# A change to a kernel

A Trainium2 kernel in raw Bass. Each change is traced through the code before it is run; then its result is given, and at the end why.

## The inputs

The reference program's inputs, by name, type and shape:

~~~text
x: float32 [4, 512, 512]
fside_BxS2xS2_0: float32 [4, 512, 512]
ctx_1024: float32 [4, 512, 256]
g_xattn: float32 [1]
g_ffn: float32 [1]
L0_ffn_gate_kernel: float32 [512, 8]
L0_ffn_wi_0: float32 [8, 512, 512]
L0_ffn_wi_1: float32 [8, 512, 512]
L0_ffn_wo: float32 [8, 512, 512]
~~~

## The kernel

This version passes the check below. Parts that the changes do not touch are left out, as marked.

~~~python
import concourse.bass as bass
from concourse import mybir
from concourse.alu_op_type import AluOpType as ALU
from contextlib import ExitStack
F32, BF16, F16 = mybir.dt.float32, mybir.dt.bfloat16, mybir.dt.float16
I32, U32 = mybir.dt.int32, mybir.dt.uint32
ACT = mybir.ActivationFunctionType
AX = mybir.AxisListType
P = 128
B, T, D = 4, 512, 512
I = 256
E, M, TOPK = 8, 512, 2
TJ = T // P
DC, IC, MC = D // P, I // P, M // P
NT = B * TJ
SLOT_TILES = B * T * TOPK // P + E - 1
IDX_COLS = SLOT_TILES + 3
ROW = D + E
EPS_Q, QMAX, EPS_LN = 1e-6, 127.0, 1e-5
MAGIC = 1.5 * 2.0 ** 23
KC = 3 * DC
KW = KC * M
LAST_LOWS = 6
RING = 4
SPLIT_SCALE = 2.0 ** 8
H_TOP = 2.0 ** 12
def program(nc, x, guw, dw, g_xattn, g_ffn, gate_kernel, wi_0, wi_1, wo, out):
    rows = nc.dram_tensor("token_rows", [B * T, ROW], F32, kind="Internal").ap()
# ... lines 29 to 36 left out
    with ctx:
        def sb(name, shape, dt):
            return ctx.enter_context(nc.sbuf_tensor(name, shape, dt))
        def pb(name):
            return ctx.enter_context(nc.psum_tensor(name, [P, 512], F32))
        experts = sb("experts", [P, E, KC, 2, M], F16)
        flat = experts[:].rearrange("p e k h n -> p (e k h n)").bitcast(F32)
        LATE = 3
        cursor = [(E - LATE) * KW]
        def early(words):
            at = cursor[0]
            cursor[0] += words
            assert cursor[0] <= E * KW
            return flat[:, at:at + words]
        X1 = early(TJ * D).rearrange("p (j d) -> p j d", d=D)
        W1 = early(TJ * D).rearrange("p (r d) -> p r d", d=D)
# ... lines 53 to 55 left out
        FREED = (cursor[0] - (E - LATE) * KW) // M
        XR = early(TJ * D).rearrange("p (j d) -> p j d", d=D)
        t2_words = early(8 * I)
        T2 = t2_words.rearrange("p (k i) -> p k i", i=I)
        XN2 = t2_words.rearrange("p (j d) -> p j d", d=D)
        A = early(TJ * I).rearrange("p (j i) -> p j i", i=I)
        W2 = early(TJ * I).rearrange("p (r i) -> p r i", i=I)
# ... lines 63 to 66 left out
        REGION = 3328
        region = sb("region", [P, REGION], F32)
        def part(at, words):
            assert at + words <= REGION
            return region[:, at:at + words]
        s1_row = part(0, D)
# ... lines 73 to 75 left out
        OT = part(1792, 2 * D).rearrange("p (s d) -> p s d", s=2)
# ... lines 77 to 80 left out
        RT = 8 * P + NT * IDX_COLS
# ... lines 82 to 86 left out
        G = part(0, 2 * ROW).rearrange("p (s c) -> p s c", s=2)
        YS = part(2 * ROW, D)
# ... lines 89 to 91 left out
        XT = ring[:, 0, :].bitcast(F16).rearrange("p (h c s) -> p h c s", h=2, c=DC)
        HT = ring[:, 1, :].bitcast(F16).rearrange("p (h c s) -> p h c s", h=2, c=MC)
        SIL, HH = ring[:, 2, :], ring[:, 3, :]
# ... lines 95 to 134 left out
        TV = [pb(f"TV{k}") for k in range(2)]
        TA = [pb(f"TA{k}") for k in range(2)]
        RB = [pb(f"RB{k}") for k in range(2)]
        AC = [pb(f"AC{k}") for k in range(2)]
        counts = dict(
            x1_in=(1, 0), w1_in=(1, 0), w2_in=(0, 1), xr_in=(0, 1), x_out_done=(0, 1), rows_done=(0, 1),
            var1_ready=(1, 0), sd1_ready=(1, 0), norm1_ready=(1, 0), xn1_ready=(TJ, 0),
            var2_ready=(0, 1), sd2_ready=(0, 1), norm2_ready=(0, 1), xn2_ready=(0, TJ),
            tv_full=(2 * DC, 2 * IC), tv_free=(2 * DC, 2 * IC),
            ta_full=(2 * DC, 2 * IC + TJ), ta_free=(2 * DC, 2 * IC + TJ), ac_full=(TJ, TJ), ac_free=(TJ, TJ),
            ratio1_ready=(1, 0), root1_ready=(1, 0), smooth1_ready=(1, 0),
            ratio2_ready=(0, 1), root2_ready=(0, 1), smooth2_ready=(0, 1),
            s1_row_full=(1, 0), s1_row_ready=(1, 0), inv1_full=(1, 0), rows2_full=(0, 1), s2_row_ready=(0, 1),
            w1_scaled=(TJ, 0), w2_scaled=(0, TJ), qx_ready=(1, 0), qw1_ready=(1, 0), qa_ready=(0, 1), qw2_ready=(0, 1),
            magic1_ready=(8, 0), magic2_ready=(0, 8), scale1_full=(1, 0), scale1_ready=(1, 0),
            scale2_full=(0, 1), scale2_ready=(0, 1), silu_ready=(TJ, 0), a_ready=(TJ, 0),
            x2_ready=(0, TJ), logits_full=(0, 1), logits_sb=(0, 1), logits_t_full=(0, 1),
            high_ready=(KC, 0), low_ready=(KC, 0),
        )
        names = """ident_zero consts_ready gates_in gate_in experts_split tanh_ready w_out_done v_chain v_passed pe_passed
            exp_ready diff_ready cw_row_ready mask_ready counts_full onehot_ready
            onehot_u_ready spare_full onehot_used slots_ready p_chain p_passed
            weight_taken xT_full xT_high xT_low h0_full h1_full sil_ready hh_ready
            h_scaled hT_full hT_high hT_low y_full ys_ready ys_free cw_ready scattered""".split()
        S = {n: ctx.enter_context(nc.semaphore(n)) for n in list(counts) + names}
        gathered = [ctx.enter_context(nc.semaphore(f"gathered{s}")) for s in range(2)]
        chunk_in = [ctx.enter_context(nc.semaphore(f"chunk_in{k}")) for k in range(RING)]
        block = ctx.enter_context(nc.Block())
        DMA_UNIT = {n: 16 for n in ("x1_in", "w1_in", "w2_in", "xr_in", "x_out_done", "rows_done")}
        class Values:
            def __init__(self):
                self.step, self.past = None, 0
            def enter(self, step, past):
                self.step, self.past = step, past
            def at(self, name, n):
                first, second = counts[name]
                unit = DMA_UNIT.get(name, 1)
                if self.past == 0:
                    return unit * n
                if self.past == B:
                    return unit * (first + (B - 1) * (first + second) + n)
                return self.step * (unit * (first + second)) + unit * (first + n)
        def steps(engine, body, values):
            values.enter(None, 0)
            body(0, None)
            with engine.Fori(0, B - 1) as b:
                values.enter(b, 1)
                body(b + 1, b)
            values.enter(None, B)
            body(None, B - 1)
        def cols(ap, n):
            return ap.unsqueeze(2).to_broadcast([P, ap.shape[1], n])
        expert_chunk = [[expert_v[k // DC][:, :, k % DC, :]] for k in range(KC)]
        @block.sync
        def _(sp):
            def chunk(e, k):
                sp.dma_start(ring[:, k % RING, :],
                             expert_v[k // DC][bass.ds(e, 1), :, k % DC, :].rearrange("a p n -> (a p) n")
                             ).then_inc(chunk_in[k % RING], 16)
            for k in range(RING):
                chunk(0, k)
            for k in range(RING, KC):
                sp.wait_ge(S["low_ready"], k - RING + 1)
                chunk(0, k)
            with sp.Fori(1, E) as e:
                for k in range(KC):
                    sp.wait_ge(S["low_ready"], e * KC + k - RING + 1)
                    chunk(e, k)
# ... lines 203 to 208 left out
        def low_part(engine, e, k, compute=nc.gpsimd):
            engine.wait_ge(S["high_ready"], e * KC + k + 1)
            at = experts[:, bass.ds(e, 1), k, :, :].rearrange("p a h n -> p (a h) n")
            compute.tensor_tensor(at[:, 1, :], ring[:, k % RING, :], at[:, 0, :],
                                  ALU.subtract).then_inc(S["low_ready"], 1)
        def split_turns(emit, engine, e, chunks, done=0):
            done, chunks = [done], done + chunks
            def some(n):
                for _ in range(min(n, chunks - done[0])):
                    emit(engine, e + done[0] // KC, done[0] % KC)
                    done[0] += 1
            return some
        def split_share(first, second):
            if second is None:
                return 0, 2 * KC
            return (B + 1, FREED) if first is None else (first + 1, KC)
        @block.vector
        def _(dve):
            V = nc.vector
            values = Values()
            chain = [0, 0]
            CHAIN = (12, 16)
            counts["v_chain"] = CHAIN
            def link(ins):
                chain[0] += 1
                ins.then_inc(S["v_chain"], 1)
                dve.wait_ge(S["v_chain"], values.at("v_chain", chain[0]))
            def gap():
                dve.sem_inc(S["v_passed"], 1)
            dve.sem_inc(S["tv_free"], 2)
            dve.sem_inc(S["ac_free"], 2)
            def body(first, second):
                chain[0] = 0
                at = values.at
                two = second is not None
                one = first is not None
                ac = [0]
                def statistics(h, tile_of, ready):
                    gap()
                    for j in range(TJ):
                        last = V.bn_stats(bst[:, h, j, :], tile_of(j))
                    link(last)
                    gap()
                    for j in range(TJ):
                        last = V.bn_aggr(mv[:, h, j, :], bst[:, h, j, :])
                    link(last)
                    V.tensor_scalar(var_eps[:, h, :], mv[:, h, :, 1], EPS_LN, None, ALU.add).then_inc(S[ready], 1)
                def normaliser(h, sd_ready, ready):
                    dve.wait_ge(S[sd_ready], at(sd_ready, 1))
                    link(V.reciprocal(rstd[:, h, :], sd[:, h, :]))
                    V.scalar_tensor_tensor(shift[:, h, :], mv[:, h, :, 0], -1.0, rstd[:, h, :],
                                           ALU.mult, ALU.mult).then_inc(S[ready], 1)
                def column_maxima(h, which, n):
                    for c in range(n):
                        dve.wait_ge(S["tv_full"], at("tv_full", tv[0] + 1))
                        V.tensor_reduce(amax[:, h, which, c:c + 1], TV[tv[0] % 2][:], axis=AX.X,
                                        op=ALU.max, apply_absolute_value=True).then_inc(S["tv_free"], 1)
                        tv[0] += 1
                def smoothing_ratio(h, n, ready):
                    dve.wait_ge(S["tv_free"], 2 + at("tv_free", tv[0]))
                    link(V.tensor_scalar(amax_c[:, h, :, 0:n], amax[:, h, :, 0:n], EPS_Q, None, ALU.max))
                    link(V.reciprocal(amax_r[:, h, 0:n], amax_c[:, h, 0, 0:n]))
                    V.tensor_tensor(ratio[:, h, 0:n], amax_c[:, h, 1, 0:n], amax_r[:, h, 0:n],
                                    ALU.mult).then_inc(S[ready], 1)
                def smoothing(h, n, root_ready, ready):
                    dve.wait_ge(S[root_ready], at(root_ready, 1))
                    link(V.tensor_scalar(smooth[:, h, 0, 0:n], smooth[:, h, 0, 0:n], EPS_Q, None, ALU.max))
                    V.reciprocal(smooth[:, h, 1, 0:n], smooth[:, h, 0, 0:n]).then_inc(S[ready], 1)
                def row_scales(h, which, tiles, ready):
                    link(V.tensor_reduce(rowmax[:, h, which, :], tiles, axis=AX.X, op=ALU.max,
                                         apply_absolute_value=True))
                    link(V.tensor_scalar(qscale[:, h, which, :], rowmax[:, h, which, :], EPS_Q, 1.0 / QMAX,
                                         ALU.max, ALU.mult))
                    V.reciprocal(qinv[:, h, which, :], qscale[:, h, which, :]).then_inc(S[ready], 1)
                tv = [0]
                if one:
                    dve.wait_ge(S["x1_in"], at("x1_in", 1))
                    statistics(0, lambda j: X1[:, j, :], "var1_ready")
                if two:
                    column_maxima(1, 1, IC)
                    column_maxima(1, 0, IC)
                    smoothing_ratio(1, IC, "ratio2_ready")
                if one:
                    normaliser(0, "sd1_ready", "norm1_ready")
                    column_maxima(0, 0, DC)
                if two:
                    smoothing(1, IC, "root2_ready", "smooth2_ready")
                    dve.wait_ge(S["s2_row_ready"], at("s2_row_ready", 1))
                    for j in range(TJ):
                        last = V.tensor_tensor(T2[:, 4 + j, :], A[:, j, :], RB[1][:, I:2 * I], ALU.mult)
                    link(last)
                    row_scales(1, 1, T2[:, 4:8, :], "qa_ready")
                if one:
                    column_maxima(0, 1, DC)
                    smoothing_ratio(0, DC, "ratio1_ready")
                if two:
                    dve.wait_ge(S["w2_scaled"], at("w2_scaled", TJ))
                    row_scales(1, 0, T2[:, 0:4, :], "qw2_ready")
                if one:
                    smoothing(0, DC, "root1_ready", "smooth1_ready")
                    dve.wait_ge(S["inv1_full"], at("inv1_full", 1))
                    for j in range(TJ):
                        last = V.tensor_tensor(T1[:, 4 + j, :], X1[:, j, :], RB[0][:], ALU.mult)
                    link(last)
                    row_scales(0, 1, T1[:, 4:8, :], "qx_ready")
                if two:
                    dve.wait_ge(S["scale2_ready"], at("scale2_ready", 1))
                    for j in range(TJ):
                        dve.wait_ge(S["ac_full"], at("ac_full", ac[0] + 1))
                        if j >= 2:
                            dve.wait_ge(S["x2_ready"], at("x2_ready", j - 1))
                        V.scalar_tensor_tensor(OT[:, j % 2, :], AC[j % 2][:], qscale[:, 1, 1, j:j + 1],
                                               w2_scale_row, ALU.mult, ALU.mult).then_inc(S["ac_free"], 1)
                        ac[0] += 1
                if one:
                    dve.wait_ge(S["w1_scaled"], at("w1_scaled", TJ))
                    row_scales(0, 0, T1[:, 0:4, :], "qw1_ready")
                if two:
                    dve.wait_ge(S["x2_ready"], at("x2_ready", TJ))
                    statistics(1, lambda j: XR[:, j, :], "var2_ready")
                if one:
                    dve.wait_ge(S["scale1_ready"], at("scale1_ready", 1))
                    for j in range(TJ):
                        dve.wait_ge(S["ac_full"], at("ac_full", ac[0] + 1))
                        V.scalar_tensor_tensor(T1[:, j, :], AC[j % 2][:], qscale[:, 0, 1, j:j + 1],
                                               w1_scale_row, ALU.mult, ALU.mult).then_inc(S["ac_free"], 1)
                        ac[0] += 1
                if two:
                    normaliser(1, "sd2_ready", "norm2_ready")
                    dve.wait_ge(S["logits_t_full"], at("logits_t_full", 1))
                    link(V.tensor_copy(logits[:].rearrange("p j e -> p (j e)"), AC[1][:, 0:TJ * E]))
                    gap()
                    for j in range(TJ):
# ... lines 342 to 346 left out
                    link(last)
                    V.tensor_copy(top[:, bass.ds(second * TJ, TJ), :], row_top[:])
                    link(V.tensor_copy(choice[:, bass.ds(second * TJ, TJ), :], row_top_i[:, :, 0:2]))
                want = (CHAIN[0] if one else 0) + (CHAIN[1] if two else 0)
                assert chain[0] <= want, chain[0]
                if chain[0] < want:
                    dve.sem_inc(S["v_chain"], want - chain[0])
            dve.wait_ge(S["consts_ready"], 1)
            steps(dve, body, values)
            dve.wait_ge(S["ac_free"], 2 + TJ * 2 * B)
            base = sum(CHAIN) * B
            chain[0] = 0
            def link(ins):
                chain[0] += 1
                ins.then_inc(S["v_chain"], 1)
                dve.wait_ge(S["v_chain"], base + chain[0])
            oh = [rt[k].rearrange("p e n -> p (e n)").rearrange("p (n e) -> p n e", e=E) for k in range(2)]
            diff, prob1, prob2, den = (tm[:, k, 0:NT] for k in (1, 2, 3, 4))
# ... lines 365 to 458 left out
            def take_weights(at, s, turn):
                dve.wait_ge(gathered[s], turn * 16)
                V.tensor_tensor(cwm, G[:, s, D:ROW], slot_onehot[:, bass.ds(at, 1), :].rearrange("p a e -> p (a e)"),
                                ALU.mult).then_inc(S["weight_taken"], 1)
# ... lines 463 to 480 left out
                V.tensor_scalar(hcap, hmax, 1e-30, 1.0 / H_TOP, ALU.max, ALU.mult).then_inc(S["v_chain"], 1)
# ... lines 482 to 485 left out
            def output(n):
                dve.wait_ge(S["y_full"], n)
                dve.wait_ge(S["ys_free"], n)
                V.tensor_scalar(YS, RB[0][:], cwy, None, ALU.mult).then_inc(S["ys_ready"], 1)
# ... lines 490 to 517 left out
        def _(act):
            C = nc.scalar
            values = Values()
            def load(dst, src, row, sem):
                act.dma_start(dst, src[bass.ds(row, 1)].rearrange("a p j d -> (a p) j d")).then_inc(S[sem], 16)
# ... lines 523 to 525 left out
            act.dma_start(gates[:, 1:2], g_ffn.unsqueeze(0).to_broadcast([P, 1])).then_inc(S["gates_in"], 16)
            act.dma_start(gate_sb[:], gate_kernel.rearrange("(c p) e -> p c e", p=P)).then_inc(S["gate_in"], 16)
            load(W2, dw_v, 0, "w2_in")
            load(XR, x_v, 0, "xr_in")
            act.sem_inc(S["ta_free"], 2)
            act.wait_ge(S["gates_in"], 32)
            C.activation(tanh_g[:], gates[:], ACT.Tanh).then_inc(S["tanh_ready"], 1)
            act.wait_ge(S["tanh_ready"], 1)
            def body(first, second):
                at = values.at
                one, two = first is not None, second is not None
                ta = [0]
                high = split_turns(high_part, act, *split_share(first, second))
                def evacuate(dst, bias):
                    act.wait_ge(S["ta_full"], at("ta_full", ta[0] + 1))
                    bank = TA[ta[0] % 2][:]
                    if len(dst.shape) == 3:
                        bank = bank.rearrange("p (c t) -> p c t", c=dst.shape[1])
                    C.activation(dst, bank, ACT.Copy, bias=bias).then_inc(S["ta_free"], 1)
                    ta[0] += 1
                def deviations(h, wait, ready):
                    act.wait_ge(S[wait], at(wait, 1))
                    C.activation(sd[:, h, :], var_eps[:, h, :], ACT.Sqrt).then_inc(S[ready], 1)
                def smooth_root(h, n, wait, ready):
                    act.wait_ge(S[wait], at(wait, 1))
                    C.activation(smooth[:, h, 0, 0:n], ratio[:, h, 0:n], ACT.Sqrt).then_inc(S[ready], 1)
                def normalise(h, wait, src, dst, ready):
                    act.wait_ge(S[wait], at(wait, 1))
                    for j in range(TJ):
                        C.activation(dst[:, j, :], src[:, j, :], ACT.Identity, bias=shift[:, h, j:j + 1],
                                     scale=rstd[:, h, j:j + 1]).then_inc(S[ready], 1)
                def round_rows(h, which, tiles, wait, ready):
                    act.wait_ge(S[wait], at(wait, 1))
                    for j in range(TJ):
                        C.activation(tiles[:, j, :], tiles[:, j, :], ACT.Copy, bias=MAGIC,
                                     scale=qinv[:, h, which, j:j + 1]).then_inc(S[ready], 1)
                if one:
                    deviations(0, "var1_ready", "sd1_ready")
                if two:
                    smooth_root(1, IC, "ratio2_ready", "root2_ready")
                high(2)
                if one:
                    normalise(0, "norm1_ready", X1, X1, "xn1_ready")
                if two:
                    act.wait_ge(S["rows2_full"], at("rows2_full", 1))
                    C.activation(s2_row, RB[1][:, 0:I], ACT.Copy).then_inc(S["s2_row_ready"], 1)
                    round_rows(1, 1, T2[:, 4:8, :], "qa_ready", "magic2_ready")
                    for c in range(IC):
                        evacuate(aqT[:, c, :], -MAGIC)
                high(3)
                if one:
                    smooth_root(0, DC, "ratio1_ready", "root1_ready")
                    act.wait_ge(S["s1_row_full"], at("s1_row_full", 1))
                    C.activation(s1_row, RB[0][:], ACT.Copy).then_inc(S["s1_row_ready"], 1)
                if two:
                    round_rows(1, 0, T2[:, 0:4, :], "qw2_ready", "magic2_ready")
                    load(W2, dw_v, (second + 1) % B, "w2_in")
                    for c in range(IC):
                        evacuate(w2qT[:, c, :], -MAGIC)
                    act.wait_ge(S["scale2_full"], at("scale2_full", 1))
                    C.activation(w2_scale_row, RB[1][:], ACT.Copy,
                                 scale=tanh_g[:, 0:1]).then_inc(S["scale2_ready"], 1)
                high(2)
                if one:
                    round_rows(0, 1, T1[:, 4:8, :], "qx_ready", "magic1_ready")
                    load(X1, x_v, (first + 1) % B, "x1_in")
                    for c in range(DC):
                        evacuate(xqT[:, c, :], -MAGIC)
                high(2)
                if one:
                    round_rows(0, 0, T1[:, 0:4, :], "qw1_ready", "magic1_ready")
                    load(W1, guw_v, (first + 1) % B, "w1_in")
                    for c in range(DC):
                        evacuate(w1qT[:, c, :], -MAGIC)
                    act.wait_ge(S["scale1_full"], at("scale1_full", 1))
                    C.activation(w1_scale_row, RB[0][:], ACT.Copy).then_inc(S["scale1_ready"], 1)
                if two:
                    deviations(1, "var2_ready", "sd2_ready")
                    act.dma_start(out_v[:, bass.ds(second * TJ, TJ), :], XR).then_inc(S["x_out_done"], 16)
                    normalise(1, "norm2_ready", XR, XN2, "xn2_ready")
                if one:
                    for j in range(TJ):
                        act.wait_ge(S["ac_free"], 2 + at("ac_free", (TJ if two else 0) + j + 1))
                        C.activation(T1[:, 4 + j, 0:I], T1[:, j, 0:I], ACT.Silu).then_inc(S["silu_ready"], 1)
                if two:
                    act.wait_ge(S["xn2_ready"], at("xn2_ready", TJ))
                    act.dma_start(rows_v[:, bass.ds(second * TJ, TJ), 0:D], XN2).then_inc(S["rows_done"], 16)
                    for j in range(TJ):
                        evacuate(xn2T[:, :, j * P:(j + 1) * P], 0.0)
                    act.wait_ge(S["logits_full"], at("logits_full", 1))
                    C.activation(logits_e[0:E, :], AC[0][0:E, :], ACT.Copy).then_inc(S["logits_sb"], 1)
                if not one:
                    act.wait_ge(S["x1_in"], 16 * (B + 1))
                    act.wait_ge(S["w1_in"], 16 * (B + 1))
                high(3 * KC)
                if two:
                    act.wait_ge(S["x_out_done"], at("x_out_done", 1))
                    load(XR, x_v, (second + 1) % B, "xr_in")
                    act.wait_ge(S["rows_done"], at("rows_done", 1))
            steps(act, body, values)
            act.wait_ge(S["diff_ready"], 1)
# ... lines 627 to 635 left out
            def x_high(at):
                act.wait_ge(S["xT_full"], at + 1)
                C.activation(XT[:, 0].rearrange("p c s -> p (c s)"), TV[0][:], ACT.Copy,
                             scale=SPLIT_SCALE).then_inc(S["xT_high"], 1)
            def silu(at):
                act.wait_ge(S["h0_full"], at + 1)
                C.activation(SIL, AC[0][:], ACT.Silu, scale=SPLIT_SCALE ** -2).then_inc(S["sil_ready"], 1)
            def h_high(at):
                act.wait_ge(S["hT_full"], at + 1)
                C.activation(HT[:, 0].rearrange("p c s -> p (c s)"), TV[1][:], ACT.Copy).then_inc(S["hT_high"], 1)
# ... lines 646 to 657 left out
        def _(pe):
            T_ = nc.tensor
            values = Values()
            pe.wait_ge(S["consts_ready"], 1)
            pe.wait_ge(S["gate_in"], 16)
            def body(first, second):
                at = values.at
                one, two = first is not None, second is not None
                tv, ta, ac = [0], [0], [0]
                def transposes(k, banks, full, free, tiles):
                    pe.wait_ge(S[free], 1 + at(free, k[0]))
                    for n, t in enumerate(tiles):
                        last = T_.transpose(banks[k[0] % 2][:, n * P:(n + 1) * P], t, ident[:])
                    last.then_inc(S[full], 1)
                    k[0] += 1
                def to_vector(tiles):
                    transposes(tv, TV, "tv_full", "tv_free", tiles)
                def to_scalar(tiles):
                    transposes(ta, TA, "ta_full", "ta_free", tiles)
                def chunks(tiles, n):
                    return [[tiles[:, j, c * P:(c + 1) * P] for j in range(TJ)] for c in range(n)]
                def spread(bank, at_col, col, n):
                    for c in range(n):
                        last = T_.matmul(bank[:, at_col + c * P:at_col + (c + 1) * P],
                                         col[:, c:c + 1].to_broadcast([P, P]), ident[:], start=True, stop=True)
                    return last
                def product(aT, wT, n):
                    for j in range(TJ):
                        pe.wait_ge(S["ac_free"], 1 + at("ac_free", ac[0]))
                        for c in range(n):
                            last = T_.matmul(AC[j % 2][:], aT[:, c, j * P:(j + 1) * P], wT[:, c, :],
                                             start=(c == 0), stop=(c == n - 1))
                        last.then_inc(S["ac_full"], 1)
                        ac[0] += 1
                if two:
                    pe.wait_ge(S["a_ready"], at("a_ready", 0))
                    for tiles in chunks(A, IC):
                        to_vector(tiles)
                    pe.wait_ge(S["w2_in"], at("w2_in", 1))
                    for tiles in chunks(W2, IC):
                        to_vector(tiles)
                if one:
                    pe.wait_ge(S["w1_in"], at("w1_in", 1))
                    for tiles in chunks(W1, DC):
                        to_vector(tiles)
                if two:
                    pe.wait_ge(S["smooth2_ready"], at("smooth2_ready", 1))
                    spread(RB[1], 0, smooth[:, 1, 0, :], IC)
                    spread(RB[1], I, smooth[:, 1, 1, :], IC).then_inc(S["rows2_full"], 1)
                if one:
                    pe.wait_ge(S["xn1_ready"], at("xn1_ready", TJ))
                    for tiles in chunks(X1, DC):
                        to_vector(tiles)
                if two:
                    pe.wait_ge(S["magic2_ready"], at("magic2_ready", TJ))
                    for tiles in chunks(T2[:, 4:8, :], IC):
                        to_scalar(tiles)
                if one:
                    pe.wait_ge(S["smooth1_ready"], at("smooth1_ready", 1))
                    spread(RB[0], 0, smooth[:, 0, 0, :], DC).then_inc(S["s1_row_full"], 1)
                    pe.wait_ge(S["s1_row_ready"], at("s1_row_ready", 1))
                    spread(RB[0], 0, smooth[:, 0, 1, :], DC).then_inc(S["inv1_full"], 1)
                if two:
                    pe.wait_ge(S["magic2_ready"], at("magic2_ready", 8))
                    for tiles in chunks(T2[:, 0:4, :], IC):
                        to_scalar(tiles)
                    spread(RB[1], 0, qscale[:, 1, 0, :], TJ).then_inc(S["scale2_full"], 1)
                    pe.wait_ge(S["ta_free"], 2 + at("ta_free", ta[0]))
                    product(aqT, w2qT, IC)
                if one:
                    pe.wait_ge(S["magic1_ready"], at("magic1_ready", TJ))
                    for tiles in chunks(T1[:, 4:8, :], DC):
                        to_scalar(tiles)
                    pe.wait_ge(S["magic1_ready"], at("magic1_ready", 8))
                    for tiles in chunks(T1[:, 0:4, :], DC):
                        to_scalar(tiles)
                    spread(RB[0], 0, qscale[:, 0, 0, :], TJ).then_inc(S["scale1_full"], 1)
                    pe.wait_ge(S["ta_free"], 2 + at("ta_free", ta[0]))
                    product(xqT, w1qT, DC)
                if two:
                    for j in range(TJ):
                        pe.wait_ge(S["xn2_ready"], at("xn2_ready", j + 1))
                        to_scalar([XN2[:, j, c * P:(c + 1) * P] for c in range(DC)])
                    pe.wait_ge(S["ta_free"], 2 + at("ta_free", ta[0]))
                    pe.wait_ge(S["ac_free"], 2 + at("ac_free", ac[0]))
                    for c in range(DC):
                        last = T_.matmul(AC[0][0:E, :], gate_sb[:, c, :], xn2T[:, c, :],
# ... lines 745 to 747 left out
                    pe.sem_inc(S["pe_passed"], 1)
# ... lines 749 to 774 left out
            def transpose_h():
                for c in range(MC):
                    last = T_.transpose(TV[1][:, c * P:(c + 1) * P], HH[:, c * P:(c + 1) * P], ident[:])
                last.then_inc(S["hT_full"], 1)
# ... lines 779 to 814 left out
        def _(pool):
            G_ = nc.gpsimd
# ... lines 817 to 826 left out
            G_.iota(token16[:], pattern=[[P, 2]], base=0, channel_multiplier=1, **imprecise)
            pool.wait_ge(S["ident_zero"], 2)
            G_.affine_select(out=upper[:], in_=upper[:], compare_op=ALU.is_gt, fill=0.0, base=0,
                             pattern=[[1, P]], channel_multiplier=-1)
            G_.affine_select(out=ident[:], in_=ident[:], compare_op=ALU.not_equal, fill=1.0, base=0,
                             pattern=[[-1, P]], channel_multiplier=1).then_inc(S["consts_ready"], 1)
            def body(first, second):
                at = values.at
                one, two = first is not None, second is not None
                low = split_turns(low_part, pool, *split_share(first, second))
                low(2)
                if two:
                    pool.wait_ge(S["s2_row_ready"], at("s2_row_ready", 1))
                    for j in range(TJ):
                        G_.tensor_tensor(T2[:, j, :], W2[:, j, :], s2_row, ALU.mult).then_inc(S["w2_scaled"], 1)
                low(3)
                if one:
                    pool.wait_ge(S["s1_row_ready"], at("s1_row_ready", 1))
                    for j in range(TJ):
                        G_.tensor_tensor(T1[:, j, :], W1[:, j, :], s1_row, ALU.mult).then_inc(S["w1_scaled"], 1)
                low(2)
                if two:
                    pool.wait_ge(S["xr_in"], at("xr_in", 1))
                    for j in range(TJ):
                        pool.wait_ge(S["ac_free"], 2 + at("ac_free", j + 1))
                        G_.tensor_tensor(XR[:, j, :], XR[:, j, :], OT[:, j % 2, :], ALU.add).then_inc(S["x2_ready"], 1)
                low(2)
                if one:
                    for j in range(TJ):
                        pool.wait_ge(S["silu_ready"], at("silu_ready", j + 1))
                        G_.tensor_tensor(A[:, j, :], T1[:, 4 + j, 0:I], T1[:, j, I:2 * I],
                                         ALU.mult).then_inc(S["a_ready"], 1)
                low(3 * KC)
            steps(pool, body, values)
            def take(dst, at, n):
                G_.tensor_copy(dst, slot_token[:, bass.ds(at, 1)]).then_inc(S["p_chain"], 1)
                pool.wait_ge(S["p_chain"], n)
                pool.sem_inc(S["p_passed"], 1)
            def gather(s):
                G_.indirect_dma_start(out=G[:, s, :], out_offset=None, in_=rows,
                                      in_offset=bass.IndirectOffsetOnAxis(ap=idx_gather[:, s:s + 1], axis=0),
                                      ).then_inc(gathered[s], 16)
            def scatter():
                G_.indirect_dma_start(out=out_rows, in_=YS, in_offset=None, compute_op=ALU.add,
                                      out_offset=bass.IndirectOffsetOnAxis(ap=idx_scatter[:, 0:1], axis=0),
                                      ).then_inc(S["scattered"], 16)
# ... lines 873 to 906 left out
_INS = ["x", "fside_BxS2xS2_0", "ctx_1024", "g_xattn", "g_ffn", "L0_ffn_gate_kernel", "L0_ffn_wi_0", "L0_ffn_wi_1", "L0_ffn_wo"]
def kernel(**inputs):
# ... lines 909 to 913 left out
    for name in _INS:
        a = np.ascontiguousarray(inputs[name])
        arrays[f"in_{name}"] = a
        args.append(nc.dram_tensor(f"in_{name}", a.shape, mybir.dt.from_np(a.dtype), kind="ExternalInput").ap())
    args.append(nc.dram_tensor("out", (B, T, D), F32, kind="ExternalOutput").ap())
# ... lines 919 to 921 left out
~~~

## The check

Each version is built for the chip and then run in the instruction-level simulator with its race detector on. The run must end, and the outputs must be finite and agree with the reference within bounds. A version can fail by a data race, a semaphore race, a deadlock, NaN or inf, wrong values, a read of memory that it has not written, or a refusal by the build. The simulator fills memory that was never written with NaN and refuses most reads of bytes that still belong to an earlier tile.

## Change 1, to the kernel above

~~~diff
--- before.py
+++ after.py
@@ -21,6 +21,7 @@
 KC = 3 * DC
 KW = KC * M
 LAST_LOWS = 6
+LEAD_SPLITS = 6
 RING = 4
 SPLIT_SCALE = 2.0 ** 8
 H_TOP = 2.0 ** 12
@@ -137,21 +138,23 @@
         RB = [pb(f"RB{k}") for k in range(2)]
         AC = [pb(f"AC{k}") for k in range(2)]
         counts = dict(
-            x1_in=(1, 0), w1_in=(1, 0), w2_in=(0, 1), xr_in=(0, 1), x_out_done=(0, 1), rows_done=(0, 1),
-            var1_ready=(1, 0), sd1_ready=(1, 0), norm1_ready=(1, 0), xn1_ready=(TJ, 0),
-            var2_ready=(0, 1), sd2_ready=(0, 1), norm2_ready=(0, 1), xn2_ready=(0, TJ),
-            tv_full=(2 * DC, 2 * IC), tv_free=(2 * DC, 2 * IC),
-            ta_full=(2 * DC, 2 * IC + TJ), ta_free=(2 * DC, 2 * IC + TJ), ac_full=(TJ, TJ), ac_free=(TJ, TJ),
-            ratio1_ready=(1, 0), root1_ready=(1, 0), smooth1_ready=(1, 0),
-            ratio2_ready=(0, 1), root2_ready=(0, 1), smooth2_ready=(0, 1),
-            s1_row_full=(1, 0), s1_row_ready=(1, 0), inv1_full=(1, 0), rows2_full=(0, 1), s2_row_ready=(0, 1),
-            w1_scaled=(TJ, 0), w2_scaled=(0, TJ), qx_ready=(1, 0), qw1_ready=(1, 0), qa_ready=(0, 1), qw2_ready=(0, 1),
-            magic1_ready=(8, 0), magic2_ready=(0, 8), scale1_full=(1, 0), scale1_ready=(1, 0),
-            scale2_full=(0, 1), scale2_ready=(0, 1), silu_ready=(TJ, 0), a_ready=(TJ, 0),
-            x2_ready=(0, TJ), logits_full=(0, 1), logits_sb=(0, 1), logits_t_full=(0, 1),
-            high_ready=(KC, 0), low_ready=(KC, 0),
+            x1_in=(1, 0, 0), w1_in=(1, 0, 0), w2_in=(0, 1, 0), xr_in=(0, 0, 1),
+            x_out_done=(0, 0, 1), rows_done=(0, 0, 1),
+            var1_ready=(1, 0, 0), sd1_ready=(1, 0, 0), norm1_ready=(1, 0, 0), xn1_ready=(TJ, 0, 0),
+            var2_ready=(0, 0, 1), sd2_ready=(0, 0, 1), norm2_ready=(0, 0, 1), xn2_ready=(0, 0, TJ),
+            tv_full=(2 * DC, IC, IC), tv_free=(2 * DC, IC, IC),
+            ta_full=(0, 2 * DC, 2 * IC + TJ), ta_free=(0, 2 * DC, 2 * IC + TJ),
+            ac_full=(0, TJ, TJ), ac_free=(0, TJ, TJ),
+            ratio1_ready=(0, 1, 0), root1_ready=(0, 1, 0), smooth1_ready=(0, 1, 0),
+            ratio2_ready=(0, 0, 1), root2_ready=(0, 0, 1), smooth2_ready=(0, 0, 1),
+            s1_row_full=(0, 1, 0), s1_row_ready=(0, 1, 0), inv1_full=(0, 1, 0),
+            rows2_full=(0, 0, 1), s2_row_ready=(0, 0, 1), w1_scaled=(0, TJ, 0), w2_scaled=(0, 0, TJ),
+            qx_ready=(0, 1, 0), qw1_ready=(0, 1, 0), qa_ready=(0, 0, 1), qw2_ready=(0, 0, 1),
+            magic1_ready=(0, 8, 0), magic2_ready=(0, 0, 8), scale1_full=(0, 1, 0), scale1_ready=(0, 1, 0),
+            scale2_full=(0, 0, 1), scale2_ready=(0, 0, 1), silu_ready=(0, TJ, 0), a_ready=(0, TJ, 0),
+            x2_ready=(0, 0, TJ), logits_full=(0, 0, 1), logits_sb=(0, 0, 1), logits_t_full=(0, 0, 1),
         )
-        names = """ident_zero consts_ready gates_in gate_in experts_split tanh_ready w_out_done v_chain v_passed pe_passed
+        names = """high_ready low_ready ident_zero consts_ready gates_in gate_in experts_split tanh_ready w_out_done v_chain v_passed pe_passed
             exp_ready diff_ready cw_row_ready mask_ready counts_full onehot_ready
             onehot_u_ready spare_full onehot_used slots_ready p_chain p_passed
             weight_taken xT_full xT_high xT_low h0_full h1_full sil_ready hh_ready
@@ -162,26 +165,24 @@
         block = ctx.enter_context(nc.Block())
         DMA_UNIT = {n: 16 for n in ("x1_in", "w1_in", "w2_in", "xr_in", "x_out_done", "rows_done")}
         class Values:
-            def __init__(self):
-                self.step, self.past = None, 0
-            def enter(self, step, past):
-                self.step, self.past = step, past
+            def enter(self, loop_step, whole):
+                self.loop_step, self.whole = loop_step, whole
             def at(self, name, n):
-                first, second = counts[name]
                 unit = DMA_UNIT.get(name, 1)
-                if self.past == 0:
-                    return unit * n
-                if self.past == B:
-                    return unit * (first + (B - 1) * (first + second) + n)
-                return self.step * (unit * (first + second)) + unit * (first + n)
+                before = unit * (sum(c * w for c, w in zip(counts[name], self.whole)) + n)
+                if self.loop_step is None:
+                    return before
+                return self.loop_step * (unit * sum(counts[name])) + before
         def steps(engine, body, values):
-            values.enter(None, 0)
-            body(0, None)
+            values.enter(None, (0, 0, 0))
+            body(0, None, None)
+            values.enter(None, (1, 0, 0))
+            body(1, 0, None)
             with engine.Fori(0, B - 1) as b:
-                values.enter(b, 1)
-                body(b + 1, b)
-            values.enter(None, B)
-            body(None, B - 1)
+                values.enter(b, (2, 1, 0))
+                body(b + 2, b + 1, b)
+            values.enter(None, (B + 1, B, B - 1))
+            body(None, None, B - 1)
         def cols(ap, n):
             return ap.unsqueeze(2).to_broadcast([P, ap.shape[1], n])
         expert_chunk = [[expert_v[k // DC][:, :, k % DC, :]] for k in range(KC)]
@@ -218,16 +219,16 @@
                     emit(engine, e + done[0] // KC, done[0] % KC)
                     done[0] += 1
             return some
-        def split_share(first, second):
+        def split_share(lead, first, second):
             if second is None:
-                return 0, 2 * KC
-            return (B + 1, FREED) if first is None else (first + 1, KC)
+                return (0, LEAD_SPLITS, 0) if first is None else (0, 2 * KC - LEAD_SPLITS, LEAD_SPLITS)
+            return (B + 1, FREED, 0) if first is None else (first + 1, KC, 0)
         @block.vector
         def _(dve):
             V = nc.vector
             values = Values()
-            chain = [0, 0]
-            CHAIN = (12, 16)
+            chain = [0]
+            CHAIN = (3, 8, 15)
             counts["v_chain"] = CHAIN
             def link(ins):
                 chain[0] += 1
@@ -237,11 +238,10 @@
                 dve.sem_inc(S["v_passed"], 1)
             dve.sem_inc(S["tv_free"], 2)
             dve.sem_inc(S["ac_free"], 2)
-            def body(first, second):
+            def body(lead, first, second):
                 chain[0] = 0
                 at = values.at
-                two = second is not None
-                one = first is not None
+                ahead, one, two = (row is not None for row in (lead, first, second))
                 ac = [0]
                 def statistics(h, tile_of, ready):
                     gap()
@@ -281,31 +281,24 @@
                                          ALU.max, ALU.mult))
                     V.reciprocal(qinv[:, h, which, :], qscale[:, h, which, :]).then_inc(S[ready], 1)
                 tv = [0]
-                if one:
-                    dve.wait_ge(S["x1_in"], at("x1_in", 1))
-                    statistics(0, lambda j: X1[:, j, :], "var1_ready")
                 if two:
                     column_maxima(1, 1, IC)
-                    column_maxima(1, 0, IC)
                     smoothing_ratio(1, IC, "ratio2_ready")
                 if one:
-                    normaliser(0, "sd1_ready", "norm1_ready")
-                    column_maxima(0, 0, DC)
+                    smoothing_ratio(0, DC, "ratio1_ready")
                 if two:
                     smoothing(1, IC, "root2_ready", "smooth2_ready")
+                if one:
+                    smoothing(0, DC, "root1_ready", "smooth1_ready")
+                if two:
                     dve.wait_ge(S["s2_row_ready"], at("s2_row_ready", 1))
                     for j in range(TJ):
                         last = V.tensor_tensor(T2[:, 4 + j, :], A[:, j, :], RB[1][:, I:2 * I], ALU.mult)
                     link(last)
                     row_scales(1, 1, T2[:, 4:8, :], "qa_ready")
-                if one:
-                    column_maxima(0, 1, DC)
-                    smoothing_ratio(0, DC, "ratio1_ready")
-                if two:
                     dve.wait_ge(S["w2_scaled"], at("w2_scaled", TJ))
                     row_scales(1, 0, T2[:, 0:4, :], "qw2_ready")
                 if one:
-                    smoothing(0, DC, "root1_ready", "smooth1_ready")
                     dve.wait_ge(S["inv1_full"], at("inv1_full", 1))
                     for j in range(TJ):
                         last = V.tensor_tensor(T1[:, 4 + j, :], X1[:, j, :], RB[0][:], ALU.mult)
@@ -323,6 +316,11 @@
                 if one:
                     dve.wait_ge(S["w1_scaled"], at("w1_scaled", TJ))
                     row_scales(0, 0, T1[:, 0:4, :], "qw1_ready")
+                    column_maxima(1, 0, IC)
+                if ahead:
+                    dve.wait_ge(S["x1_in"], at("x1_in", 1))
+                    statistics(0, lambda j: X1[:, j, :], "var1_ready")
+                    normaliser(0, "sd1_ready", "norm1_ready")
                 if two:
                     dve.wait_ge(S["x2_ready"], at("x2_ready", TJ))
                     statistics(1, lambda j: XR[:, j, :], "var2_ready")
@@ -335,6 +333,10 @@
                         ac[0] += 1
                 if two:
                     normaliser(1, "sd2_ready", "norm2_ready")
+                if ahead:
+                    column_maxima(0, 0, DC)
+                    column_maxima(0, 1, DC)
+                if two:
                     dve.wait_ge(S["logits_t_full"], at("logits_t_full", 1))
                     link(V.tensor_copy(logits[:].rearrange("p j e -> p (j e)"), AC[1][:, 0:TJ * E]))
                     gap()
@@ -347,14 +349,11 @@
                     link(last)
                     V.tensor_copy(top[:, bass.ds(second * TJ, TJ), :], row_top[:])
                     link(V.tensor_copy(choice[:, bass.ds(second * TJ, TJ), :], row_top_i[:, :, 0:2]))
-                want = (CHAIN[0] if one else 0) + (CHAIN[1] if two else 0)
-                assert chain[0] <= want, chain[0]
-                if chain[0] < want:
-                    dve.sem_inc(S["v_chain"], want - chain[0])
+                assert chain[0] == sum(c for c, here in zip(CHAIN, (ahead, one, two)) if here), chain[0]
             dve.wait_ge(S["consts_ready"], 1)
             steps(dve, body, values)
             dve.wait_ge(S["ac_free"], 2 + TJ * 2 * B)
-            base = sum(CHAIN) * B
+            base = sum(CHAIN) * B + CHAIN[0]
             chain[0] = 0
             def link(ins):
                 chain[0] += 1
@@ -531,11 +530,11 @@
             act.wait_ge(S["gates_in"], 32)
             C.activation(tanh_g[:], gates[:], ACT.Tanh).then_inc(S["tanh_ready"], 1)
             act.wait_ge(S["tanh_ready"], 1)
-            def body(first, second):
+            def body(lead, first, second):
                 at = values.at
-                one, two = first is not None, second is not None
+                ahead, one, two = (row is not None for row in (lead, first, second))
                 ta = [0]
-                high = split_turns(high_part, act, *split_share(first, second))
+                high = split_turns(high_part, act, *split_share(lead, first, second))
                 def evacuate(dst, bias):
                     act.wait_ge(S["ta_full"], at("ta_full", ta[0] + 1))
                     bank = TA[ta[0] % 2][:]
@@ -559,24 +558,23 @@
                     for j in range(TJ):
                         C.activation(tiles[:, j, :], tiles[:, j, :], ACT.Copy, bias=MAGIC,
                                      scale=qinv[:, h, which, j:j + 1]).then_inc(S[ready], 1)
-                if one:
-                    deviations(0, "var1_ready", "sd1_ready")
                 if two:
                     smooth_root(1, IC, "ratio2_ready", "root2_ready")
-                high(2)
-                if one:
-                    normalise(0, "norm1_ready", X1, X1, "xn1_ready")
+                if one:
+                    smooth_root(0, DC, "ratio1_ready", "root1_ready")
+                high(1)
                 if two:
                     act.wait_ge(S["rows2_full"], at("rows2_full", 1))
                     C.activation(s2_row, RB[1][:, 0:I], ACT.Copy).then_inc(S["s2_row_ready"], 1)
+                if one:
+                    act.wait_ge(S["s1_row_full"], at("s1_row_full", 1))
+                    C.activation(s1_row, RB[0][:], ACT.Copy).then_inc(S["s1_row_ready"], 1)
+                high(2)
+                if two:
                     round_rows(1, 1, T2[:, 4:8, :], "qa_ready", "magic2_ready")
                     for c in range(IC):
                         evacuate(aqT[:, c, :], -MAGIC)
-                high(3)
-                if one:
-                    smooth_root(0, DC, "ratio1_ready", "root1_ready")
-                    act.wait_ge(S["s1_row_full"], at("s1_row_full", 1))
-                    C.activation(s1_row, RB[0][:], ACT.Copy).then_inc(S["s1_row_ready"], 1)
+                high(1)
                 if two:
                     round_rows(1, 0, T2[:, 0:4, :], "qw2_ready", "magic2_ready")
                     load(W2, dw_v, (second + 1) % B, "w2_in")
@@ -591,10 +589,10 @@
                     load(X1, x_v, (first + 1) % B, "x1_in")
                     for c in range(DC):
                         evacuate(xqT[:, c, :], -MAGIC)
-                high(2)
-                if one:
                     round_rows(0, 0, T1[:, 0:4, :], "qw1_ready", "magic1_ready")
                     load(W1, guw_v, (first + 1) % B, "w1_in")
+                high(2)
+                if one:
                     for c in range(DC):
                         evacuate(w1qT[:, c, :], -MAGIC)
                     act.wait_ge(S["scale1_full"], at("scale1_full", 1))
@@ -602,7 +600,12 @@
                 if two:
                     deviations(1, "var2_ready", "sd2_ready")
                     act.dma_start(out_v[:, bass.ds(second * TJ, TJ), :], XR).then_inc(S["x_out_done"], 16)
+                if ahead:
+                    deviations(0, "var1_ready", "sd1_ready")
+                if two:
                     normalise(1, "norm2_ready", XR, XN2, "xn2_ready")
+                if ahead:
+                    normalise(0, "norm1_ready", X1, X1, "xn1_ready")
                 if one:
                     for j in range(TJ):
                         act.wait_ge(S["ac_free"], 2 + at("ac_free", (TJ if two else 0) + j + 1))
@@ -614,9 +617,10 @@
                         evacuate(xn2T[:, :, j * P:(j + 1) * P], 0.0)
                     act.wait_ge(S["logits_full"], at("logits_full", 1))
                     C.activation(logits_e[0:E, :], AC[0][0:E, :], ACT.Copy).then_inc(S["logits_sb"], 1)
-                if not one:
+                if not ahead:
                     act.wait_ge(S["x1_in"], 16 * (B + 1))
                     act.wait_ge(S["w1_in"], 16 * (B + 1))
+                    act.wait_ge(S["tv_free"], 2 + at("tv_free", 0))
                 high(3 * KC)
                 if two:
                     act.wait_ge(S["x_out_done"], at("x_out_done", 1))
@@ -660,9 +664,9 @@
             values = Values()
             pe.wait_ge(S["consts_ready"], 1)
             pe.wait_ge(S["gate_in"], 16)
-            def body(first, second):
+            def body(lead, first, second):
                 at = values.at
-                one, two = first is not None, second is not None
+                ahead, one, two = (row is not None for row in (lead, first, second))
                 tv, ta, ac = [0], [0], [0]
                 def transposes(k, banks, full, free, tiles):
                     pe.wait_ge(S[free], 1 + at(free, k[0]))
@@ -693,31 +697,18 @@
                     pe.wait_ge(S["a_ready"], at("a_ready", 0))
                     for tiles in chunks(A, IC):
                         to_vector(tiles)
-                    pe.wait_ge(S["w2_in"], at("w2_in", 1))
-                    for tiles in chunks(W2, IC):
-                        to_vector(tiles)
-                if one:
-                    pe.wait_ge(S["w1_in"], at("w1_in", 1))
-                    for tiles in chunks(W1, DC):
-                        to_vector(tiles)
-                if two:
                     pe.wait_ge(S["smooth2_ready"], at("smooth2_ready", 1))
                     spread(RB[1], 0, smooth[:, 1, 0, :], IC)
                     spread(RB[1], I, smooth[:, 1, 1, :], IC).then_inc(S["rows2_full"], 1)
-                if one:
-                    pe.wait_ge(S["xn1_ready"], at("xn1_ready", TJ))
-                    for tiles in chunks(X1, DC):
-                        to_vector(tiles)
-                if two:
-                    pe.wait_ge(S["magic2_ready"], at("magic2_ready", TJ))
-                    for tiles in chunks(T2[:, 4:8, :], IC):
-                        to_scalar(tiles)
                 if one:
                     pe.wait_ge(S["smooth1_ready"], at("smooth1_ready", 1))
                     spread(RB[0], 0, smooth[:, 0, 0, :], DC).then_inc(S["s1_row_full"], 1)
                     pe.wait_ge(S["s1_row_ready"], at("s1_row_ready", 1))
                     spread(RB[0], 0, smooth[:, 0, 1, :], DC).then_inc(S["inv1_full"], 1)
                 if two:
+                    pe.wait_ge(S["magic2_ready"], at("magic2_ready", TJ))
+                    for tiles in chunks(T2[:, 4:8, :], IC):
+                        to_scalar(tiles)
                     pe.wait_ge(S["magic2_ready"], at("magic2_ready", 8))
                     for tiles in chunks(T2[:, 0:4, :], IC):
                         to_scalar(tiles)
@@ -725,6 +716,9 @@
                     pe.wait_ge(S["ta_free"], 2 + at("ta_free", ta[0]))
                     product(aqT, w2qT, IC)
                 if one:
+                    pe.wait_ge(S["w2_in"], at("w2_in", 1))
+                    for tiles in chunks(W2, IC):
+                        to_vector(tiles)
                     pe.wait_ge(S["magic1_ready"], at("magic1_ready", TJ))
                     for tiles in chunks(T1[:, 4:8, :], DC):
                         to_scalar(tiles)
@@ -734,6 +728,13 @@
                     spread(RB[0], 0, qscale[:, 0, 0, :], TJ).then_inc(S["scale1_full"], 1)
                     pe.wait_ge(S["ta_free"], 2 + at("ta_free", ta[0]))
                     product(xqT, w1qT, DC)
+                if ahead:
+                    pe.wait_ge(S["w1_in"], at("w1_in", 1))
+                    for tiles in chunks(W1, DC):
+                        to_vector(tiles)
+                    pe.wait_ge(S["xn1_ready"], at("xn1_ready", TJ))
+                    for tiles in chunks(X1, DC):
+                        to_vector(tiles)
                 if two:
                     for j in range(TJ):
                         pe.wait_ge(S["xn2_ready"], at("xn2_ready", j + 1))
@@ -830,11 +831,10 @@
                              pattern=[[1, P]], channel_multiplier=-1)
             G_.affine_select(out=ident[:], in_=ident[:], compare_op=ALU.not_equal, fill=1.0, base=0,
                              pattern=[[-1, P]], channel_multiplier=1).then_inc(S["consts_ready"], 1)
-            def body(first, second):
+            def body(lead, first, second):
                 at = values.at
-                one, two = first is not None, second is not None
-                low = split_turns(low_part, pool, *split_share(first, second))
-                low(2)
+                ahead, one, two = (row is not None for row in (lead, first, second))
+                low = split_turns(low_part, pool, *split_share(lead, first, second))
                 if two:
                     pool.wait_ge(S["s2_row_ready"], at("s2_row_ready", 1))
                     for j in range(TJ):
@@ -850,7 +850,8 @@
                     for j in range(TJ):
                         pool.wait_ge(S["ac_free"], 2 + at("ac_free", j + 1))
                         G_.tensor_tensor(XR[:, j, :], XR[:, j, :], OT[:, j % 2, :], ALU.add).then_inc(S["x2_ready"], 1)
-                low(2)
+                low(1)
+                low(1)
                 if one:
                     for j in range(TJ):
                         pool.wait_ge(S["silu_ready"], at("silu_ready", j + 1))
~~~

### Trace

1. The hunks, in order.
 - `LEAD_SPLITS = 6` is a new constant.
 - `counts` becomes triples (lead, first, second). `high_ready` and `low_ready` move into `names`.
 - `Values.at` and `steps` now run (0,–,–), (1,0,–), a three-trip loop (b+2, b+1, b), and (–,–,3).
 - `split_share` gets a `done` offset. `CHAIN = (3, 8, 15)` comes with an exact assert and a new `base`.
 - DVE: the X1 statistics, the normaliser and the W1/X1 maxima go to the lead row. The W2 maxima go to the first row. All of these move later in the body.
 - Act: `deviations(0)` and `normalise(0)` move after row two's `deviations(1)` and the output DMA. `smooth_root` and the row copies move earlier. The `high` calls are redistributed, and a `tv_free` wait is added in the last pass.
 - PE: the transposes of W1, X1 and W2 move later. Pool: `low` calls are redistributed.

2. Does the new `at` match the increments? x1_in is (1,0,0), and lead runs 0,1,2,3,4. The initial load gives 16. `load(X1, ...)` in the passes with first = 0..3 gives 80 in all.
 - Pass 0 waits 16 and pass 1 waits 32.
 - Loop trip b waits 16b + 48, which is 48, 64, 80.
 - w2_in is (0,1,0): PE waits 16 in pass 1 and 16b + 32 in the loop. Those values are met by the initial load and by the loads for second = 0,1,2.
 The numbers agree.

3. Do the TV banks pair correctly? With DC=4 and IC=2, PE emits A (2), W2 (2), W1 (4), X1 (4). DVE consumes `column_maxima(1, 1, IC)`, `(1, 0, IC)`, `(0, 0, DC)`, `(0, 1, DC)`. The order and the counts (8, 2, 2) coincide. In pass 1 `smoothing_ratio(0)` waits `2 + 8` on tv_free, which covers every lead maximum. No mismatch arises here.

4. Are X1, W1 and W2 overwritten too early? X1 for row f is read into T1 before `qx_ready`. Act rounds T1 after that and only then issues `load(X1, ...)`. W1 is guarded in the same way by w1_scaled, then qw1_ready. W2 is guarded by w2_scaled, then qw2_ready. The older PE transposes precede the maxima from which those scales derive. These guards hold.

5. Can `high(1)` in the last pass overwrite X1, which shares expert 5's bytes, before lead 4 is finished with it? `smooth_root(1, IC, "ratio2_ready", ...)` comes first on Act. ratio2_ready needs the maxima of A, and PE transposes A after lead 4's X1 and W1. The Trainium skill's tensor engine page states that matmuls start and complete in program order. The later tv_free wait is 2 + 8·5 + 2·4 + 2·3 = 56. The order closes. The body of high_part is left out.

6. Do the split turns block? Chunk n waits for low_ready n−3 through SP.
 - Pass 0 has six highs. Pool's `low(3)` and `low(2)` supply lows without needing another input, so chunks 4 and 5 arrive.
 - In a loop trip Act has issued 1, 3, 4, 6, 8 highs at its first five calls. Pool does 3, 5, 7 lows before the A products. Highs 5 and 6 need lows 1 and 2, from `low(3)`. Highs 7 and 8 need lows 3 and 4, from `low(3)` and `low(2)`; the latter follows w1_scaled, which depends only on s1_row_ready.
 No cycle comes from the ring.

7. Do the chain counts fit? Lead: statistics 2 + normaliser 1 = 3. First: ratio 2, smoothing 1, T1 1, row scales 4 = 8. Second, from printed lines: 2 + 1 + 1 + 4 + 2 + 1 = 11, then the logits copy, the `link(last)` and the choice link make 14. Lines 342 to 346 are left out and may hold one more, so the assert on 15 stays undecided on the printed lines. The old limit of 16 allows that extra link.

8. Does pass 1 (lead 1, first 0) run? DVE reaches `var1_ready`, then `normaliser(0, "sd1_ready", ...)` waits for 2. Act, with no row two, skips `deviations(1)`. Once w1qT and the scale row are evacuated it runs `deviations(0)`, and sd1_ready becomes 2. PE's product fills two AC banks and waits. DVE leaves the normaliser, waits scale1_ready (already given) and drains AC. PE then transposes W1, and X1 after `normalise(0)`. Pass 1 ends.

9. Loop trip b=0 is the first pass with lead 2 and second 0 together. Which of the two sets of statistics comes first on each engine?
 DVE, after `column_maxima(1, 0, IC)`, in program order:
 - `statistics(0, ..., "var1_ready")`, making var1_ready 3;
 - `normaliser(0, "sd1_ready", "norm1_ready")`, whose first line is `dve.wait_ge(S[sd_ready], at(sd_ready, 1))`. With whole (2,1,0) the value is 3;
 - only then `dve.wait_ge(S["x2_ready"], ...)` and `statistics(1, ..., "var2_ready")`.
 Act, in program order:
 - `deviations(1, "var2_ready", "sd2_ready")`, whose first line waits var2_ready at 0 + 1 = 1;
 - the output DMA;
 - only then `deviations(0, "var1_ready", "sd1_ready")`.

10. Could another increment release either wait? sd1_ready is incremented only by Act's `deviations(0)`: once in pass 0 and once in pass 1, so it stands at 2 against a wait of 3. var2_ready is incremented only by DVE's `statistics(1)`. It has not run yet, so the value is 0 against a wait of 1. DVE holds var2_ready behind sd1_ready, and Act holds sd1_ready behind var2_ready. Each queue runs its waits in program order, so no schedule of PE, Pool or DMA changes this.

11. Does the trip reach that point? Act's earlier waits (scale2_full, ta_full, qw1_ready, scale1_full) come from DVE and PE work placed before the normaliser. The product for row two is drained by DVE before it. Row one's AC work can stay pending, because scale1_full precedes that product. Both engines therefore arrive at their crossed waits.

12. Weighing: no earlier overwrite or count fault was found in passes 0 and 1. The assert in step 7 is the only earlier uncertainty, and it rests on unseen lines. The crossed sd1_ready/var2_ready waits are certain on every schedule at the first loop trip. The forecast is a deadlock between the vector and scalar queues.

Verdict before the run: it deadlocks (chance of passing: 3 in 100).

### Result

The version deadlocked.

~~~text
DeadlockException: Deadlock detected!
simulate(): machine quiescent with 24 timeline(s) still parked — deadlock:
  core 0 I-1264: parked on SemWait { wait: SyncWait { sync_type: semaphore, id: 110, ant_name: Some("var2_ready"), wait_mode: sem_ge_reg, wait_value: None, wait_reg: Some("Activation_tmp_1086") }, receive_overhead_ns: 8 }
  core 0 I-140: parked on SemWait { wait: SyncWait { sync_type: semaphore, id: 150, ant_name: Some("low_ready"), wait_mode: sem_ge_reg, wait_value: None, wait_reg: Some("SP_tmp_137") }, receive_overhead_ns: 0 }
  core 0 I-1956: parked on SemWait { wait: SyncWait { sync_type: semaphore, id: 119, ant_name: Some("ac_free"), wait_mode: sem_ge_reg, wait_value: None, wait_reg: Some("PE_tmp_1953") }, receive_overhead_ns: 29 }
  core 0 I-3148: parked on SemWait { wait: SyncWait { sync_type: semaphore, id: 143, ant_name: Some("silu_ready"), wait_mode: sem_ge_reg, wait_value: None, wait_reg: Some("Pool_tmp_3145") }, receive_overhead_ns: 35 }
[cut]
~~~

## Trying a fix

Steps 9 and 10 found this: I-1264 is Act's `deviations(1)` parked on `var2_ready`, standing at 0 against 1, while DVE needs `sd1_ready` 3 and has 2. Act must take row one's statistics first, as DVE does. The message is cut before any vector entry.

~~~diff
--- before.py
+++ after.py
@@ -598,10 +598,9 @@
                     act.wait_ge(S["scale1_full"], at("scale1_full", 1))
                     C.activation(w1_scale_row, RB[0][:], ACT.Copy).then_inc(S["scale1_ready"], 1)
+                if ahead:
+                    deviations(0, "var1_ready", "sd1_ready")
                 if two:
                     deviations(1, "var2_ready", "sd2_ready")
                     act.dma_start(out_v[:, bass.ds(second * TJ, TJ), :], XR).then_inc(S["x_out_done"], 16)
-                if ahead:
-                    deviations(0, "var1_ready", "sd1_ready")
-                if two:
                     normalise(1, "norm2_ready", XR, XN2, "xn2_ready")
                 if ahead:
~~~

Act answers `var1_ready` before waiting on `var2_ready`, so DVE can leave its first normaliser and reach `statistics(1)`. `normalise(1)` and `normalise(0)` then follow; the latter frees PE's X1 transposes before DVE's last maxima. No count changes. The printed waits of the loop and last trip close. The remaining risk is a race in a reordered use of a buffer whose aliases are left out, hidden until now because the loop never finished. Chance of passing: 84 in 100.

The patched version passed the check.

The pass confirms that Act's order was the fault; it was not run on a chip. The patch cures it and gives up no overlap: DVE already raises `var1_ready` ahead of `var2_ready`. "Act must take row one's statistics first" is false twice: `deviations(0, ...)` stands under `if ahead:`, so it is the lead row's, and DVE's `normaliser(0, ...)` could go behind `statistics(1, ...)` instead, which was not run. The forecast's race did not appear.

## Why change 1 failed

The rule is that neither queue passes a blocked wait, so two handshakes between the same two queues need an order in which each wait's signal can be given first. The Trainium skill's TensorE page gives ScalarE and VectorE strict FIFO queues. Before the change both queues finished half 0's statistics and deviations early in the body and reached half 1's later, in the same order. A chip would hang too (not run).

The trace in hindsight. The forecast was right, and steps 9 and 10 decided it. Step 6 is false where it says w1_scaled "depends only on s1_row_ready": in a loop trip the Pool queue also passes the s2_row_ready wait and `low(3)`, whose lows wait for high_ready. Its finding survives, since Act issues three highs by its second `high` call. Step 7 rested on left-out lines; the run got past the build, so the assert on 15 held. Step 5, and tacitly step 6, leaned on the unseen high_part. Step 11's claim that Act arrives at the crossed wait is confirmed by the message. DVE's arrival is not printed, but the pass of the patched version, which changes only Act's order, bears it out.

To carry over. When software-pipelined stages of different rows are reordered on two in-order queues, list each pair of handshakes in program order on both queues, in each kind of pass where both rows are present, and check that the two queues never stand at waits of which each one's signal is issued only behind the other wait, directly or through a third queue.
